# A change to a kernel

A Trainium2 kernel in Tile for eight cores. Each change is traced through the code before it is run; then its result is given, and at the end why.

## The inputs

From the reference program:

~~~python
kernel_name = 'mk_adj_resnorm_d4_adj_r2_f2ff0d'
~~~

The reference program's inputs, by name, type and shape, before any split over the cores:

~~~text
x: bfloat16 [8, 1024, 128]
adj: bfloat16 [1024, 1024]
L0_gnn_Wg0: bfloat16 [128, 128]
L0_gnn_bg0: bfloat16 [128]
L0_gnn_Wg1: bfloat16 [128, 128]
L0_gnn_bg1: bfloat16 [128]
L0_gnn_Wih: bfloat16 [4, 512, 128]
L0_gnn_Whh: bfloat16 [4, 512, 128]
L0_gnn_bih: bfloat16 [4, 512]
L0_gnn_bhh: bfloat16 [4, 512]
L1_gnn_w1_loop: bfloat16 [128, 128]
L1_gnn_w1_neigh: bfloat16 [128, 128]
L1_gnn_b1: bfloat16 [128]
L1_gnn_w2_loop: bfloat16 [128, 128]
L1_gnn_w2_neigh: bfloat16 [128, 128]
L1_gnn_b2: bfloat16 [128]
L2_gnn_W1: bfloat16 [256, 128]
L2_gnn_b1: bfloat16 [256]
L2_gnn_g1: bfloat16 [256]
L2_gnn_be1: bfloat16 [256]
L2_gnn_W2: bfloat16 [128, 256]
L2_gnn_b2: bfloat16 [128]
L2_gnn_g2: bfloat16 [128]
L2_gnn_be2: bfloat16 [128]
L3_gnn_W: bfloat16 [128, 128]
L3_gnn_a: bfloat16 [256, 1]
~~~

## The kernel

This version passes the check below. Parts that the changes do not touch are left out, as marked.

~~~python
import numpy as np
from concourse import bass, mybir
from concourse.masks import make_identity
from concourse.replica_groups import CoreAddress, get_dma_mask_from_physical, logical_to_physical_core_id
BF = mybir.dt.bfloat16
F32 = mybir.dt.float32
AF = mybir.ActivationFunctionType
OP = mybir.AluOpType
AX = mybir.AxisListType
ET = mybir.EngineType
RG = [list(range(8))]
EPS = 1e-5
FAST_LIMIT = 28.0
IF_ENGINES = [ET.PE, ET.Activation, ET.DVE]
def input_shard_spec():
    return {"x": (("core_a", "core_b", "hbm"), None, None)}
def kernel(tc, ins, outs):
    nc = tc.nc
    out = outs[0]
    V, S, G, T = nc.vector, nc.scalar, nc.gpsimd, nc.tensor
    def mm(o, l, r, start, stop):
        T.matmul(o, lhsT=l, rhs=r, start=start, stop=stop, skip_group_check=True)
    with tc.sbuf_pool(name="const", bufs=1) as cp, tc.sbuf_pool(name="work", bufs=2) as wp, tc.manual_schedule(engines={ET.PE, ET.Activation, ET.DVE}):
        banks = [tc.psum_pool(name="ps", bufs=8)]
        pools = [banks[0].__enter__()]
        def swap_pool(name, bufs):
            if banks[0] is not None:
                banks[0].__exit__(None, None, None)
            banks[0] = tc.psum_pool(name=name, bufs=bufs) if bufs else None
            pools[0] = banks[0].__enter__() if bufs else None
        def ps(shape, dtype=F32):
            return pools[0].tile(shape, dtype, tag="b", name="bank")
        def pair():
            return [ps([128, 4, 128]), ps([128, 4, 128])]
        ident = cp.tile([128, 128], BF, name="ident")
        make_identity(nc, ident[:])
        vrow = cp.tile([10, 128], BF, name="vrow")
        G.dma_start(out=vrow[0:1, :], in_=ins["L1_gnn_b1"].rearrange("(o h) -> o h", o=1))
        G.dma_start(out=vrow[1:2, :], in_=ins["L1_gnn_b2"].rearrange("(o h) -> o h", o=1))
        G.dma_start(out=vrow[2:4, :], in_=ins["L2_gnn_g1"].rearrange("(o h) -> o h", o=2))
        G.dma_start(out=vrow[4:6, :], in_=ins["L2_gnn_be1"].rearrange("(o h) -> o h", o=2))
        G.dma_start(out=vrow[6:7, :], in_=ins["L2_gnn_g2"].rearrange("(o h) -> o h", o=1))
        G.dma_start(out=vrow[7:8, :], in_=ins["L2_gnn_be2"].rearrange("(o h) -> o h", o=1))
        G.dma_start(out=vrow[8:10, :], in_=ins["L3_gnn_a"].rearrange("(o h) z -> o (h z)", o=2))
        x_tok = cp.tile([128, 8, 128], BF, name="x_tok")
        nc.sync.dma_start(out=x_tok[:], in_=ins["x"][0].rearrange("(p k) d -> p k d", k=8))
        wg0 = cp.tile([128, 128], BF, name="wg0")
        S.dma_start(out=wg0[:], in_=ins["L0_gnn_Wg0"][:, :])
        bgr = cp.tile([1, 1, 128], BF, name="bgr")
        S.dma_start(out=bgr[:, 0, :], in_=ins["L0_gnn_bg0"][:].rearrange("(o h) -> o h", o=1))
        adj = cp.tile([128, 8, 1024], BF, name="adj")
        adj_v = ins["adj"][:, :].rearrange("(p k) s -> p k s", k=8)
        for k in range(8):
            nc.sync.dma_start(out=adj[:, k, :], in_=adj_v[:, k, :])
        bg1 = cp.tile([128, 128], BF, name="bg1")
        S.dma_start(out=bg1[:], in_=ins["L0_gnn_bg1"][:].rearrange("(o h) -> o h", o=1).broadcast_to([128, 128]))
        wg1 = cp.tile([128, 128], BF, name="wg1")
        S.dma_start(out=wg1[:], in_=ins["L0_gnn_Wg1"][:, :])
        wih = cp.tile([128, 16, 128], BF, name="wih", tag="wih")
        nc.sync.dma_start(out=wih[:], in_=ins["L0_gnn_Wih"].rearrange("p (g h) d -> h (p g) d", h=128))
        whh = cp.tile([128, 12, 128], BF, name="whh")
        nc.sync.dma_start(out=whh[:], in_=ins["L0_gnn_Whh"][1:4].rearrange("p (g h) d -> h (p g) d", h=128))
        brow = cp.tile([128, 2048], BF, name="brow", tag="brow")
# ... lines 64 to 66 left out
        w1l = cp.tile([128, 128], BF, name="w1l")
        w1n = cp.tile([128, 128], BF, name="w1n")
        w2l = cp.tile([128, 128], BF, name="w2l")
        w2n = cp.tile([128, 128], BF, name="w2n")
        w1r = cp.tile([128, 2, 128], BF, name="w1r")
        w2r = cp.tile([128, 256], BF, name="w2r")
        wx = cp.tile([128, 128], BF, name="wx")
# ... lines 74 to 83 left out
        sel1 = cp.tile([48, 4], F32, name="sel1")
        sel1_d = nc.inline_tensor(w6.reshape(48, 4))
        nc.sync.dma_start(out=sel1[:], in_=sel1_d[:, :])
        w2 = np.tile(np.diag([-1 / 8, 1 / 8]).astype(np.float32), (8, 1))
        sel2 = cp.tile([16, 2], F32, name="sel2")
        sel2_d = nc.inline_tensor(w2)
        nc.sync.dma_start(out=sel2[:], in_=sel2_d[:, :])
        negm = cp.tile([128, 128], BF, name="negm")
        V.memset(negm[:], -1.0)
        onesm = cp.tile([128, 512], BF, name="onesm")
        V.memset(onesm[:], 1.0)
        bg4 = cp.tile([128, 4, 128], BF, name="bg4")
        V.memset(bg4[:], 0.0)
        epsc = cp.tile([128, 2], F32, name="epsc")
        V.memset(epsc[:, 0:1], EPS)
        V.memset(epsc[:, 1:2], 4 * EPS)
        cent = cp.tile([128, 128], BF, name="cent")
        V.tensor_scalar(out=cent[:], in0=ident[:], scalar1=-1.0 / 128, scalar2=None, op0=OP.add)
        ident3 = cp.tile([128, 128], BF, name="ident3")
        V.tensor_scalar(out=ident3[:], in0=ident[:], scalar1=3.0, scalar2=None, op0=OP.mult)
        cent4 = cp.tile([128, 4, 128], BF, name="cent4")
        for i in range(4):
            V.tensor_copy(out=cent4[:, i, :], in_=cent[:])
        onef = cp.tile([128, 128], F32, name="onef")
        V.memset(onef[:], 1.0)
        identf = cp.tile([128, 128], F32, name="identf")
        V.tensor_copy(out=identf[:], in_=ident[:])
        def evac(dst0, src0, dst1, src1):
            V.tensor_copy(out=dst0, in_=src0)
            S.activation(out=dst1, in_=src1, func=AF.Identity)
        dinvd = cp.tile([128, 1], F32, name="dinvd")
        V.memset(dinvd[:], 1.0)
        def preload(func, t):
            S.activation(out=t[:], in_=t[:], func=func, scale=0.0)
        preload(AF.Sigmoid, dinvd)
        def warm(n):
            warm_into(ps([128, 4, 128]), n)
        def warm_into(w_ps, n):
            for i in range(n):
                mm(w_ps[:], ident[:], onesm[:].rearrange("p (a b) -> p a b", a=4), True, True)
        def transpose_half(src, h):
            t_ps = ps([128, 4, 128], BF)
            for k in range(4):
                T.transpose(out=t_ps[:, k, :], in_=src[:, 4 * h + k, :], identity=ident[:])
            return t_ps
        def transpose_tok(src, name, e0=None):
            t = wp.tile([128, 8, 128], BF, name=name, tag="tT")
            p0, p1 = transpose_half(src, 0), transpose_half(src, 1)
            evac(t[:, 0:4, :], p0[:], t[:, 4:8, :], p1[:])
            return t
        xT = cp.tile([128, 8, 128], BF, name="xT")
        w_ps = ps([128, 4, 128])
        for i in range(18):
            mm(w_ps[:, 0, :], negm[:], negm[:], True, True)
        p0, p1 = transpose_half(x_tok, 0), transpose_half(x_tok, 1)
        evac(xT[:, 0:4, :], p0[:], xT[:, 4:8, :], p1[:])
        V.tensor_copy(out=bg4[0:1], in_=bgr[:].broadcast_to([1, 4, 128]))
        def dense_mm(srcT, w, brow_ap):
            z_ps = pair()
            if brow_ap is not None:
                for c in range(2):
                    mm(z_ps[c][:], onesm[:, 0:128], brow_ap, True, False)
            for k in range(8):
                mm(z_ps[k // 4][:, k % 4, :], srcT[:, k, :], w[:], brow_ap is None and k % 4 == 0, k % 4 == 3)
            return z_ps
        def evac_pair(z_ps, name, tag):
            z = wp.tile([128, 8, 128], BF, name=name, tag=tag)
            evac(z[:, 0:4, :], z_ps[0][:], z[:, 4:8, :], z_ps[1][:])
            return z
        adjT = cp.tile([128, 8, 1024], BF, name="adjT")
        adj_s = adj[:].rearrange("p k (q s) -> p k s q", s=8)
        def adj_tr(k, on_s=False):
            a_ps = ps([128, 8, 128], BF)
            for s in range(8):
                T.transpose(out=a_ps[:, s, :], in_=adj_s[:, k, s, :], identity=ident[:])
            dst = adjT[:, :, k * 128:(k + 1) * 128]
            if not on_s:
                V.tensor_copy(out=dst, in_=a_ps[:])
            else:
                S.activation(out=dst, in_=a_ps[:], func=AF.Identity)
        def adj_part(h_ps, z, c, ss, first=None, last=None):
            for s in ss:
                mm(h_ps[c][:], z[:, s, :], adjT[:, s, c * 512:(c + 1) * 512], s == first, s == last)
        def relu_evac(h_ps, dst, bias=None):
            if bias is None:
                V.tensor_scalar(out=dst[:, 0:4, :], in0=h_ps[0][:], scalar1=0.0, scalar2=None, op0=OP.max)
                S.activation(out=dst[:, 4:8, :], in_=h_ps[1][:], func=AF.Relu)
            else:
                V.tensor_scalar(out=dst[:, 0:4, :], in0=h_ps[0][:], scalar1=bias, scalar2=0.0, op0=OP.add, op1=OP.max)
                S.activation(out=dst[:, 4:8, :], in_=h_ps[1][:], func=AF.Relu, bias=bias)
        def adj_tr_split(k):
            for i in range(2):
                a_ps = ps([128, 4, 128], BF)
                for s in range(4):
                    T.transpose(out=a_ps[:, s, :], in_=adj_s[:, k, 4 * i + s, :], identity=ident[:])
                dst = adjT[:, 4 * i:4 * i + 4, k * 128:(k + 1) * 128]
                if i == 0:
                    V.tensor_copy(out=dst, in_=a_ps[:])
                else:
                    S.activation(out=dst, in_=a_ps[:], func=AF.Identity)
        wihT = cp.tile([128, 16, 128], BF, name="wihT", tag="wihT")
        whhT = cp.tile([128, 12, 128], BF, name="whhT")
        def tr_blocks(dst, src, lo, hi):
            t_ps = ps([128, 8, 128], BF)
            for j in range(lo, hi):
                T.transpose(out=t_ps[:, j - lo, :], in_=src[:, j, :], identity=ident[:])
            return lambda: V.tensor_copy(out=dst[:, lo:hi, :], in_=t_ps[:, 0:hi - lo, :])
        adj_tr(0)
        z0_ps = dense_mm(xT, wg0, bg4[:])
# ... lines 193 to 199 left out
        h1 = wp.tile([128, 8, 128], BF, name="h1", tag="h")
# ... lines 201 to 204 left out
        adj_part(h1_ps, z0, 0, range(6, 8), None, 7)
        V.tensor_scalar(out=h1[:, 0:4, :], in0=h1_ps[0][:], scalar1=0.0, scalar2=None, op0=OP.max)
        z1 = wp.tile([128, 8, 128], BF, name="z1", tag="z")
        z1_ps = pair()
        def z1_mm(c):
            for k in range(4 * c, 4 * c + 4):
                mm(z1_ps[c][:, k % 4, :], h1[:, k, :], wg1[:], k % 4 == 0, k % 4 == 3)
            V.tensor_tensor(out=z1[:, 4 * c:4 * c + 4, :], in0=z1_ps[c][:], in1=bg1[:].unsqueeze(1).broadcast_to([128, 4, 128]), op=OP.add)
        adj_part(h1_ps, z0, 1, range(0, 5), 0)
        z1_mm(0)
        adj_part(h1_ps, z0, 1, range(5, 8), None, 7)
        S.activation(out=h1[:, 4:8, :], in_=h1_ps[1][:], func=AF.Relu)
        h2_ps = [ps([128, 8, 64]), ps([128, 8, 64])]
        adjT_pk = adjT[:].rearrange("q s (k p) -> q s k p", k=8)
        def conv2(c, ss):
            for s in ss:
                mm(h2_ps[c][:], z1[:, s, :], adjT_pk[:, s, :, 64 * c:64 * c + 64], s == 0, s == 7)
        hT = cp.tile([128, 1024], BF, name="hT")
# ... lines 223 to 226 left out
        maskT = cp.tile([128, 8, 1024], BF, name="maskT")
        def masks(ks):
            for k in ks:
                V.tensor_scalar(out=maskT[:, k, :], in0=adjT[:, k, :], scalar1=0.0, scalar2=None, op0=OP.not_equal)
        rsum = cp.tile([128, 8], F32, name="rsum")
        csum = cp.tile([128, 8], F32, name="csum")
        def pool_sum(src, dst):
            a = cp.tile([128, 8, 512], F32, name="sumA", tag="att")
            b = cp.tile([128, 8, 256], F32, name="sumB", tag="mn")
            G.tensor_tensor(out=a[:], in0=src[:, :, 0:512], in1=src[:, :, 512:1024], op=OP.add)
            cur, oth, n = a, b, 512
            while n > 1:
                n //= 2
                o = oth[:, :, 0:n] if n > 1 else dst[:].unsqueeze(2)
                G.tensor_tensor(out=o, in0=cur[:, :, 0:n], in1=cur[:, :, n:2 * n], op=OP.add)
                cur, oth = oth, cur
        pool_sum(adj, rsum)
        pool_sum(adjT, csum)
        dgt = wp.tile([128, 8, 128], F32, name="dgt", tag="f4", bufs=1)
        for k in range(8):
            G.tensor_tensor(out=dgt[:, k, :], in0=adjT[:, k, k * 128:(k + 1) * 128], in1=ident[:], op=OP.mult)
        GI, GF, GG, GO = 0, 1, 2, 3
        def windows(hf, p):
            if p == 3:
                return (0, 170) if hf == 0 else (510, 171)
            return hf * 512, 512 // p
        def xview(hf, p, s):
            base, N = windows(hf, p)
            start = base + s
            return hT[:, start:start + p * (N - 1) + 1:p], N
        def part_bias(hf, p, s, fill=0):
            N = windows(hf, p)[1]
            if p == 1:
                t = {g: ps([128, 512]) for g in (GI, GG, GO)}
                dst = {g: t[g][:] for g in t}
            else:
                t = [ps([128, 2, 256]), ps([128, 2, 256])]
                dst = {g: t[g // 2][:, g % 2, 0:N] for g in range(4) if s or g != GF}
            for i in range(fill):
                mm(t[0][:], ident[:], onesm[:].rearrange("p (a b) -> p a b", a=2), True, True)
            for g in dst:
                b = (p - 1) * 4 + g
                mm(dst[g], brow[:, b * 128:(b + 1) * 128], onesm[:, 0:N], p == 1 or g in (GI, GG), False)
            return t, dst
        def part_x(hf, p, s, xt):
            xin, N = xview(hf, p, s)
            for g in xt[1]:
                b = (p - 1) * 4 + g
                mm(xt[1][g], wihT[:, b, :], xin, False, s == 0)
            return xt
        state = {}
        class Step:
            def __init__(self, hf, p, s, xt):
                self.hf, self.p, self.s = hf, p, s
                self.t, self.dst = xt
                self.xin, self.N = xview(hf, p, s)
                self.W = 512 if p == 1 else 256
                self.sfx = ("1" if p == 1 else "") + "ab"[hf]
                self.nb = 1 if p == 1 else 2
            def tile(self, name, two=False):
                return wp.tile([128, 2, self.W] if two else [128, self.W], BF, name=name + self.sfx, bufs=self.nb)
            def part_h(self):
                if self.s > 0:
                    for g in range(4):
                        mm(self.dst[g], whhT[:, (self.p - 2) * 4 + g, :], state[self.hf][1], False, True)
            def gates(self):
                N = self.N
                self.sg, self.gg = self.tile("sg", True), self.tile("gg")
                if self.s > 0:
                    S.activation(out=self.sg[:, :, 0:N], in_=self.t[0][:, :, 0:N], func=AF.Sigmoid)
                else:
                    S.activation(out=self.sg[:, 0, 0:N], in_=self.dst[GI], func=AF.Sigmoid)
                S.activation(out=self.gg[:, 0:N], in_=self.dst[GG], func=AF.Tanh)
            def out_gate(self):
                self.so = self.tile("so")
                S.activation(out=self.so[:, 0:self.N], in_=self.dst[GO], func=AF.Sigmoid)
            def cell(self):
                N = self.N
                self.c = self.tile("c")
                if self.s == 0:
                    V.tensor_tensor(out=self.c[:, 0:N], in0=self.sg[:, 0, 0:N], in1=self.gg[:, 0:N], op=OP.mult)
                else:
                    t1, t2 = self.tile("t1"), self.tile("t2")
                    V.tensor_tensor(out=t1[:, 0:N], in0=self.sg[:, 1, 0:N], in1=state[self.hf][0], op=OP.mult)
                    V.tensor_tensor(out=t2[:, 0:N], in0=self.sg[:, 0, 0:N], in1=self.gg[:, 0:N], op=OP.mult)
                    self.t12 = t1, t2
            def cell_sum(self):
                N = self.N
                if self.s > 0:
                    V.tensor_tensor(out=self.c[:, 0:N], in0=self.t12[0][:, 0:N], in1=self.t12[1][:, 0:N], op=OP.add)
            def tanh_c(self):
                self.th = self.tile("th")
                S.activation(out=self.th[:, 0:self.N], in_=self.c[:, 0:self.N], func=AF.Tanh)
            def hidden(self):
                N = self.N
                if self.s < self.p - 1:
                    hn = self.tile("hn")
                    V.tensor_tensor(out=hn[:, 0:N], in0=self.so[:, 0:N], in1=self.th[:, 0:N], op=OP.mult)
                    state[self.hf] = (self.c[:, 0:N], hn[:, 0:N])
                else:
                    V.tensor_tensor(out=self.xin, in0=self.so[:, 0:N], in1=self.th[:, 0:N], op=OP.mult)
        steps = [(p, s) for p in (1, 2, 3, 4) for s in range(p)]
        bias, xt = {}, {}
        def pre_bias(hf, i, fill=0):
            if i < len(steps):
                bias[hf, i] = part_bias(hf, *steps[i], fill)
        def pre_x(hf, i):
            if i < len(steps):
                xt[hf, i] = part_x(hf, *steps[i], bias[hf, i])
        def tr_gates(p):
            t_ps = ps([128, 8, 128], BF)
            for j in range(4):
                T.transpose(out=t_ps[:, j, :], in_=wih[:, (p - 1) * 4 + j, :], identity=ident[:])
            for j in range(4):
                T.transpose(out=t_ps[:, 4 + j, :], in_=whh[:, (p - 2) * 4 + j, :], identity=ident[:])
            return (lambda: V.tensor_copy(out=wihT[:, (p - 1) * 4:p * 4, :], in_=t_ps[:, 0:4, :]),
                    lambda: V.tensor_copy(out=whhT[:, (p - 2) * 4:(p - 1) * 4, :], in_=t_ps[:, 4:8, :]))
# ... lines 344 to 346 left out
        S.activation(out=hT_pk[:, :, 0:64], in_=h2_ps[0][:], func=AF.Relu)
        pre_x(0, 0)
        conv2(1, range(3, 8))
        A = Step(0, 1, 0, bias[0, 0])
# ... lines 351 to 354 left out
        V.tensor_scalar(out=hT_pk[:, :, 64:128], in0=h2_ps[1][:], scalar1=0.0, scalar2=None, op0=OP.max)
# ... lines 356 to 362 left out
        vcol = cp.tile([128, 10], F32, name="vcol")
        acol = cp.tile([128, 2], BF, name="acol")
        wT = cp.tile([128, 5, 128], BF, name="wT")
        B = Step(1, 1, 0, bias[1, 0])
# ... lines 367 to 373 left out
        x3 = tr_gates(3)
        pre_x(1, 1)
        pre_bias(0, 2)
        mid, end = {1: (x3[1],)}, {1: (x3[0],)}
        for i, (p, s) in list(enumerate(steps))[1:]:
            A, B = Step(0, p, s, bias[0, i]), Step(1, p, s, bias[1, i])
# ... lines 380 to 388 left out
            pre_bias(1, i + 1)
            if not last:
                pre_x(0, i + 1)
                if s > 0:
                    pre_x(1, i + 1)
            if s > 0:
                pre_bias(0, i + 2, 2 if last else 0)
            if i == 2:
                mid[3] = tr_gates(4)
            if i == 5:
                wt_ps = ps([128, 8, 128], BF)
                for t in range(2):
                    T.transpose(out=wt_ps[:, t, :], in_=w1r[:, t, :], identity=ident[:])
                    T.transpose(out=wt_ps[:, 2 + t, :], in_=w2r[:, t * 128:(t + 1) * 128], identity=ident[:])
                T.transpose(out=wt_ps[:, 4, :], in_=wx[:], identity=ident[:])
                T.transpose(out=wt_ps[:, 5, 0:10], in_=vrow[:], identity=ident[0:10, 0:10])
                mid[6] = (lambda: V.tensor_copy(out=wT[:], in_=wt_ps[:, 0:5, :]),
                          lambda: V.tensor_copy(out=vcol[:], in_=wt_ps[:, 5, 0:10]),
                          lambda: V.tensor_copy(out=acol[:], in_=wt_ps[:, 5, 8:10]))
            B.gates()
# ... lines 409 to 419 left out
            B.tanh_c()
            B.hidden()
            if last:
                pre_x(1, i + 1)
            for f in end.get(i, ()):
                f()
        preload(AF.Sqrt, dinvd)
        v1 = pair()
        for k in range(8):
            mm(v1[k // 4][:, k % 4, :], xT[:, k, :], cent[:], k % 4 == 0, False)
        def ln_scale(v_ps, eps):
            st = wp.tile([128, 4, 6], F32, name="ln_st")
            mv = wp.tile([128, 4, 2], F32, name="ln_mv")
            sv = wp.tile([128, 4], F32, name="ln_sv")
            sq = wp.tile([128, 128], BF, name="ln_sq")
            for k in range(4):
                V.bn_stats(out=st[:, k, :], in_=v_ps[0][:, k, :])
                S.activation(out=sq[:], in_=v_ps[1][:, k, :], func=AF.Square, scale=128.0 ** -0.5, accum_out=sv[:, k:k + 1])
            for k in range(4):
                V.bn_aggr(out=mv[:, k, :], in_=st[:, k, :])
            sd = wp.tile([128, 8], F32, name="ln_sd")
            S.activation(out=sd[:, 0:4], in_=mv[:, :, 1], func=AF.Sqrt, bias=eps)
            S.activation(out=sd[:, 4:8], in_=sv[:], func=AF.Sqrt, bias=eps)
            return sd
        def ln_apply(dst, v_ps, sd, num=None):
            rs = wp.tile([128, 8], F32, name="ln_rs")
            V.reciprocal(out=rs[:, 0:4], in_=sd[:, 0:4])
            V.reciprocal(out=rs[:, 4:8], in_=sd[:, 4:8])
            if num is not None:
                V.tensor_tensor(out=rs[:], in0=num[:], in1=rs[:], op=OP.mult)
            for k in range(4):
                V.tensor_scalar(out=dst[:, k, :], in0=v_ps[0][:, k, :], scalar1=rs[:, k:k + 1], scalar2=None, op0=OP.mult)
                S.activation(out=dst[:, 4 + k, :], in_=v_ps[1][:, k, :], func=AF.Copy, scale=rs[:, 4 + k:5 + k])
        SORD = (0, 4, 1, 5, 2, 6, 3, 7)
        def residual(res, idr):
            v_ps = pair()
            for c in range(2):
                mm(v_ps[c][:], idr[:], res[:, 4 * c:4 * c + 4, :], True, False)
            return v_ps
        def add_tok(v_ps, fT, rhs=None):
            for k in range(8):
                mm(v_ps[k // 4][:, k % 4, :], fT[:, k, :], cent[:] if rhs is None else rhs[:], False, k % 4 == 3)
        add_tok(v1, hT_pk)
        x1 = cp.tile([128, 8, 128], BF, name="x1")
        rs1 = ln_scale(v1, epsc[:, 0:1])
        ln_apply(x1, v1, rs1)
        warm(8)
        ax_ps = pair()
        adj_part(ax_ps, x1, 0, SORD[0:4], 0)
        wxT = wT[:, 4, :]
        wa_ps = ps([128, 2])
        mm(wa_ps[:], wxT, acol[:], True, True)
        wc_ps = ps([128, 128])
        mm(wc_ps[:], wxT, cent[:], True, True)
        wa = cp.tile([128, 2], BF, name="wa")
        V.tensor_copy(out=wa[:], in_=wa_ps[:])
        wc = cp.tile([128, 128], BF, name="wc")
        V.tensor_copy(out=wc[:], in_=wc_ps[:])
        waf = cp.tile([128, 2], F32, name="waf")
        V.tensor_copy(out=waf[:], in_=wa[:])
        wsq = cp.tile([128, 2], F32, name="wsq")
        V.tensor_tensor(out=wsq[:], in0=waf[:], in1=waf[:], op=OP.mult)
        adj_part(ax_ps, x1, 1, SORD[0:4], 0)
        n2_ps = ps([128, 2])
        mm(n2_ps[:], onef[:], wsq[:], True, True)
        okc = cp.tile([128, 4], F32, name="okc")
        V.tensor_reduce(out=okc[:, 0:1], in_=n2_ps[:], axis=AX.X, op=OP.max)
        V.tensor_scalar(out=okc[:, 0:1], in0=okc[:, 0:1], scalar1=FAST_LIMIT, scalar2=None, op0=OP.is_lt)
        wab = cp.tile([128, 3, 128], BF, name="wab")
        for i in range(2):
            V.tensor_scalar(out=wab[:, i, :], in0=onesm[:, 0:128], scalar1=waf[:, i:i + 1], scalar2=None, op0=OP.mult)
        V.tensor_scalar(out=wab[:, 2, :], in0=onesm[:, 0:128], scalar1=waf[:, 0:1], scalar2=0.2, op0=OP.mult, op1=OP.mult)
        bad = cp.tile([1, 1], mybir.dt.int32, name="bad")
        V.tensor_scalar(out=bad[:], in0=okc[0:1, 0:1], scalar1=-1.0, scalar2=1.0, op0=OP.mult, op1=OP.add)
        for i, f in ((1, 0.8), (2, -0.8), (3, 0.2)):
            V.tensor_scalar(out=okc[:, i:i + 1], in0=okc[:, 0:1], scalar1=f, scalar2=None, op0=OP.mult)
        adj_part(ax_ps, x1, 0, SORD[4:8], None, SORD[7])
        axT = wp.tile([128, 8, 128], BF, name="axT", tag="h")
        V.tensor_copy(out=axT[:, 0:4, :], in_=ax_ps[0][:])
        x1T = wp.tile([128, 8, 128], BF, name="x1T", tag="tT")
        p0, p1 = transpose_half(x1, 0), transpose_half(x1, 1)
        S.activation(out=x1T[:, 0:4, :], in_=p0[:], func=AF.Identity)
        V.tensor_copy(out=x1T[:, 4:8, :], in_=p1[:])
        g1_ps = pair()
        g1h = wp.tile([128, 8, 128], BF, name="g1h", tag="h")
        y2_ps = pair()
        y2 = wp.tile([128, 8, 128], BF, name="y2", tag="z")
        def dense1(c):
            mm(g1_ps[c][:], w1l[:], x1T[:, 4 * c:4 * c + 4, :], True, False)
            mm(g1_ps[c][:], w1n[:], axT[:, 4 * c:4 * c + 4, :], False, True)
        def dense2(c):
            for k in range(4 * c, 4 * c + 4):
                mm(y2_ps[c][:, k % 4, :], g1h[:, k, :], w2n[:], k % 4 == 0, k % 4 == 3)
        adj_part(ax_ps, x1, 1, SORD[4:6])
        dense1(0)
        adj_part(ax_ps, x1, 1, SORD[6:8], None, SORD[7])
        V.tensor_scalar(out=g1h[:, 0:4, :], in0=g1_ps[0][:], scalar1=vcol[:, 0:1], scalar2=0.0, op0=OP.add, op1=OP.max)
        S.activation(out=axT[:, 4:8, :], in_=ax_ps[1][:], func=AF.Identity)
        dense2(0)
        dense1(1)
        S.activation(out=g1h[:, 4:8, :], in_=g1_ps[1][:], func=AF.Relu, bias=vcol[:, 0:1])
        V.tensor_copy(out=y2[:, 0:4, :], in_=y2_ps[0][:])
        g2_ps = pair()
# ... lines 523 to 526 left out
        S.activation(out=y2[:, 4:8, :], in_=y2_ps[1][:], func=AF.Identity)
        dcol = cp.tile([128, 8], F32, name="dcol")
        deg = cp.tile([128, 8], F32, name="deg")
        dinv = cp.tile([128, 8], F32, name="dinv")
        dhi = wp.tile([128, 8, 128], BF, name="dhi", tag="dm", bufs=1)
        dib = cp.tile([128, 8, 128], BF, name="dib")
        mm(g2_ps[1][:], w2l[:], g1h[:, 4:8, :], True, False)
        V.tensor_reduce(out=dcol[:], in_=dgt[:], axis=AX.X, op=OP.add)
        V.tensor_tensor(out=deg[:], in0=rsum[:], in1=csum[:], op=OP.add)
        V.scalar_tensor_tensor(out=deg[:], in0=deg[:], scalar=1.0, in1=dcol[:], op0=OP.add, op1=OP.subtract)
        S.activation(out=dinv[:], in_=deg[:], func=AF.Sqrt)
        V.reciprocal(out=dinv[:], in_=dinv[:])
        for k in range(4):
            V.tensor_scalar(out=dhi[:, k, :], in0=ident[:], scalar1=dinv[:, k:k + 1], scalar2=None, op0=OP.mult)
            S.activation(out=dhi[:, 4 + k, :], in_=ident[:], func=AF.Copy, scale=dinv[:, 4 + k:5 + k])
        adj_part(g2_ps, y2, 1, range(0, 4))
        adj_part(g2_ps, y2, 0, range(4, 8), None, 7)
        adj_part(g2_ps, y2, 1, range(4, 8), None, 7)
        v2 = residual(x1, ident3)
        g2h = wp.tile([128, 8, 128], BF, name="g2h", tag="h")
        relu_evac(g2_ps, g2h, vcol[:, 1:2])
        add_tok(v2, g2h)
        rs2 = ln_scale(v2, epsc[:, 1:2])
        xs = wp.tile([128, 8, 128], BF, name="xs", tag="z")
        d_ps = pair()
        for c in range(2):
            mm(d_ps[c][:], onesm[:, 0:128], dhi[:, 4 * c:4 * c + 4, :], True, True)
        warm(6)
        ln_apply(xs, v2, rs2, dinv)
        x2 = cp.tile([128, 8, 128], BF, name="x2")
        ln_apply(x2, v2, rs2)
        for c in range(2):
            S.activation(out=dib[:, 4 * c:4 * c + 4, :], in_=d_ps[c][:], func=AF.Identity)
        ag_ps = pair()
        adj_part(ag_ps, xs, 0, SORD[0:4], 0)
        adj_part(ag_ps, xs, 1, SORD[0:4], 0)
        for c in range(2):
            adj_part(ag_ps, xs, c, SORD[4:8])
            for j in range(4):
                k = c * 4 + j
                mm(ag_ps[c][:, j, :], xs[:, k, :], ident[:], False, j == 3)
        agT = wp.tile([128, 8, 128], BF, name="agT", tag="z")
        for c in range(2):
            V.tensor_tensor(out=agT[:, 4 * c:4 * c + 4, :], in0=ag_ps[c][:], in1=dib[:, 4 * c:4 * c + 4, :], op=OP.mult)
        yb = {}
        for c in range(2):
            for t in range(2):
                yb[t, c] = ps([128, 512])
                mm(yb[t, c][:], wT[:, 2 * 0 + t, :], agT[:, 4 * c:4 * c + 4, :], True, True)
        warm(6)
        def exchange(stat, n, sel, m, name, ks, nwarm):
            t_ps = ps([8, 128])
            T.transpose(out=t_ps[0:n, :], in_=stat[:], identity=identf[:])
            mine = wp.tile([n, 128], F32, name=name + "m", bufs=1)
            V.tensor_copy(out=mine[:], in_=t_ps[0:n, :])
            every = wp.tile([8 * n, 128], F32, name=name + "e", bufs=1)
            with tc.collective(replica_groups=RG, shared_outs=[every[:]], sems=1) as cc:
                (recv,) = cc.sems
                inc = cc.remote_dma_broadcast_einops(every[:], mine[:], remote_sem=recv, repeat="R p f -> S (R p) f")
                cc.wait_inc(recv, inc, acquire=[every[:]])
            masks(ks)
            warm(nwarm)
            r_ps = ps([128, m])
            mm(r_ps[:], every[:], sel[:], True, True)
            return r_ps
        def bn_scale_shift(r_ps, nt, gam, bet, name):
            m2 = wp.tile([128, nt], F32, name=name + "q")
            nm = wp.tile([128, nt], F32, name=name + "r")
            S.activation(out=m2[:], in_=r_ps[:, 0:nt], func=AF.Square)
            V.tensor_copy(out=nm[:], in_=r_ps[:, 0:nt])
            var = wp.tile([128, nt], F32, name=name + "v")
            for t in range(nt):
                V.scalar_tensor_tensor(out=var[:, t:t + 1], in0=r_ps[:, nt + t:nt + t + 1], scalar=m2[:, t:t + 1], in1=m2[:, t:t + 1], op0=OP.max, op1=OP.subtract)
            S.activation(out=var[:], in_=var[:], func=AF.Sqrt, bias=epsc[:, 0:1])
            V.reciprocal(out=var[:], in_=var[:])
            sc = wp.tile([128, nt], F32, name=name + "s")
            V.tensor_tensor(out=sc[:], in0=gam, in1=var[:], op=OP.mult)
            sh = wp.tile([128, nt], F32, name=name + "h")
            for t in range(nt):
                V.scalar_tensor_tensor(out=sh[:, t:t + 1], in0=nm[:, t:t + 1], scalar=sc[:, t:t + 1], in1=bet[:, t:t + 1], op0=OP.mult, op1=OP.add)
            return sc, sh
        st1 = wp.tile([128, 6], F32, name="st1", bufs=1)
        b6 = wp.tile([128, 2, 6], F32, name="b6", bufs=1)
        jk = wp.tile([128, 512], BF, name="jk", bufs=1)
        for c in range(2):
            S.activation(out=jk[:], in_=yb[0, c][:], func=AF.Identity, accum_out=st1[:, 2 + 2 * c:3 + 2 * c])
            S.activation(out=jk[:], in_=yb[0, c][:], func=AF.Square, accum_out=st1[:, 3 + 2 * c:4 + 2 * c])
            V.bn_stats(out=b6[:, c, :], in_=yb[1, c][:])
        V.bn_aggr(out=st1[:, 0:2], in_=b6[:])
        V.scalar_tensor_tensor(out=st1[:, 1:2], in0=st1[:, 0:1], scalar=st1[:, 0:1], in1=st1[:, 1:2], op0=OP.mult, op1=OP.add)
        nbe = wp.tile([128, 2], F32, name="nbe", bufs=1)
        V.tensor_copy(out=nbe[:, 0:1], in_=vcol[:, 4:5])
        V.tensor_scalar(out=nbe[:, 1:2], in0=vcol[:, 5:6], scalar1=-1.0, scalar2=None, op0=OP.mult)
        bad_v = nc.values_load(bad[0:1, 0:1], engines=IF_ENGINES, min_val=0, max_val=1)
        r1 = exchange(st1, 6, sel1, 4, "ex1", range(0, 4), 5)
        warm(6)
        sc1, sh1 = bn_scale_shift(r1, 2, vcol[:, 2:4], nbe[:], "b1")
        hb = cp.tile([128, 2, 1024], BF, name="hb", tag="wih")
        q2_ps = pair()
        for c in range(2):
            cs = slice(c * 512, (c + 1) * 512)
            S.activation(out=hb[:, 0, cs], in_=yb[0, c][:], func=AF.Relu, scale=sc1[:, 0:1], bias=sh1[:, 0:1])
            V.tensor_scalar(out=hb[:, 1, cs], in0=yb[1, c][:], scalar1=sc1[:, 1:2], scalar2=sh1[:, 1:2], op0=OP.mult, op1=OP.max)
            for t in range(2):
                mm(q2_ps[c][:], wT[:, 2 * 1 + t, :], hb[:, t, cs], t == 0, t == 1)
        st2 = wp.tile([128, 2], F32, name="st2", bufs=1)
        c6 = wp.tile([128, 2, 6], F32, name="c6", bufs=1)
        q2 = wp.tile([128, 8, 128], BF, name="q2", tag="z")
        for c in range(2):
            V.bn_stats(out=c6[:, c, :], in_=q2_ps[c][:])
            S.activation(out=q2[:, 4 * c:4 * c + 4, :], in_=q2_ps[c][:], func=AF.Identity)
        V.bn_aggr(out=st2[:], in_=c6[:])
        V.scalar_tensor_tensor(out=st2[:, 1:2], in0=st2[:, 0:1], scalar=st2[:, 0:1], in1=st2[:, 1:2], op0=OP.mult, op1=OP.add)
        v3 = residual(x2, ident)
        r2 = exchange(st2, 2, sel2, 2, "ex2", range(4, 8), 5)
        warm(5)
        sc2, sh2 = bn_scale_shift(r2, 1, vcol[:, 6:7], vcol[:, 7:8], "b2")
        csc = wp.tile([128, 128], BF, name="csc", bufs=1)
        V.tensor_scalar(out=csc[:], in0=cent[:], scalar1=sc2[:], scalar2=None, op0=OP.mult)
        shb = wp.tile([128, 128], BF, name="shb", bufs=1)
        S.activation(out=shb[:], in_=onesm[:, 0:128], func=AF.Copy, scale=sh2[:])
        for c in range(2):
            for k in range(4 * c, 4 * c + 4):
                mm(v3[c][:, k % 4, :], q2[:, k, :], csc[:], False, False)
            mm(v3[c][:], shb[:], cent4[:], False, True)
        x3 = cp.tile([128, 8, 128], BF, name="x3")
        rs3 = ln_scale(v3, epsc[:, 0:1])
        warm(9)
        ln_apply(x3, v3, rs3)
        preload(AF.Exp, dinvd)
        banks[0].__exit__(None, None, None)
        banks[0] = None
        n_pool = tc.psum_pool(name="num", bufs=4)
        n_p = n_pool.__enter__()
        n_ps = [n_p.tile([128, 2, 129], F32, tag="b", name="num") for i in range(4)]
        swap_pool("psx", 4)
        x3T = wp.tile([128, 8, 128], BF, name="x3T", tag="tT")
        for c in range(2):
            t_ps = transpose_half(x3, c)
            V.tensor_copy(out=x3T[:, 4 * c:4 * c + 4, :], in_=t_ps[:])
        swap_pool("", 0)
        with tc.If(bad_v == 1):
            swap_pool("psb", 4)
            s_ps = ps([128, 8, 2])
            for k in range(8):
                mm(s_ps[:, k, :], x3T[:, k, :], wa[:], True, True)
            sc = wp.tile([128, 8, 2], F32, name="sc", bufs=1)
            V.tensor_copy(out=sc[:], in_=s_ps[:])
            maskN = cp.tile([128, 8, 1024], BF, name="maskN", tag="mn")
            for k in range(8):
                V.tensor_scalar(out=maskN[:, k, :], in0=adj[:, k, :], scalar1=0.0, scalar2=-1e30, op0=OP.is_equal, op1=OP.mult)
            s2b_ps = pair()
            s2b = wp.tile([128, 1024], BF, name="s2b", bufs=1)
            s2b_n = s2b[:].rearrange("h (p k) -> h k p", k=8)
            for c in range(2):
                mm(s2b_ps[c][:], wab[:, 1, :], x3T[:, 4 * c:4 * c + 4, :], True, True)
                S.activation(out=s2b_n[:, 4 * c:4 * c + 4, :], in_=s2b_ps[c][:], func=AF.Identity)
            sc02 = wp.tile([128, 8], F32, name="sc02", bufs=1)
            V.tensor_scalar(out=sc02[:], in0=sc[:, :, 1], scalar1=0.2, scalar2=None, op0=OP.mult)
            mx = wp.tile([128, 8], F32, name="mx", bufs=1)
            for k in range(8):
                junk = wp.tile([128, 1024], BF, name="junk", tag="uf", bufs=5)
                V.tensor_tensor_reduce(out=junk[:], in0=s2b[:], in1=maskN[:, k, :], scale=1.0, scalar=-3.0e38, op0=OP.add, op1=OP.max, accum_out=mx[:, k:k + 1])
            zz = wp.tile([128, 8], F32, name="zz", bufs=1)
            V.tensor_tensor(out=zz[:], in0=mx[:], in1=sc[:, :, 0], op=OP.add)
            mr = wp.tile([128, 8], F32, name="mr", bufs=1)
            V.scalar_tensor_tensor(out=mr[:], in0=zz[:], scalar=0.2, in1=zz[:], op0=OP.mult, op1=OP.max)
            dm = wp.tile([128, 8, 128], BF, name="dm", tag="dm", bufs=1)
            for k in range(8):
                V.tensor_scalar(out=dm[:, k, :], in0=ident[:], scalar1=mr[:, k:k + 1], scalar2=None, op0=OP.mult)
            rows = {}
            for w in (0, 2):
                for c in range(2):
                    r_ps = ps([128, 512])
                    mm(r_ps[:], wab[:, w, :], x3T[:, 4 * c:4 * c + 4, :], True, False)
                    mm(r_ps[:], negm[:], dm[:, c * 4:(c + 1) * 4, :], False, True)
                    rows[w, c] = r_ps
            for j in range(8):
                u = wp.tile([128, 1024], BF, name="u", tag="uf", bufs=5)
                v = wp.tile([128, 1024], BF, name="v", tag="uf", bufs=5)
                for c in range(2):
                    cs = slice(512 * c, 512 * c + 512)
                    S.activation(out=u[:, cs], in_=rows[0, c][:], func=AF.Exp, bias=sc[:, j, 1:2])
                    S.activation(out=v[:, cs], in_=rows[2, c][:], func=AF.Exp, bias=sc02[:, j:j + 1])
                V.tensor_tensor(out=u[:], in0=u[:], in1=v[:], op=OP.max)
                V.tensor_scalar(out=u[:], in0=u[:], scalar1=1e30, scalar2=None, op0=OP.min)
                V.tensor_tensor(out=maskT[:, j, :], in0=u[:], in1=maskT[:, j, :], op=OP.mult)
            swap_pool("", 0)
        swap_pool("psa", 4)
        s1_ps = pair()
        mm(s1_ps[0][:], wab[:, 0, :], x3T[:, 0:4, :], True, True)
        s_ps = ps([128, 8, 2])
        for k in range(8):
            mm(s_ps[:, k, :], x3T[:, k, :], wa[:], True, True)
        mm(s1_ps[1][:], wab[:, 0, :], x3T[:, 4:8, :], True, True)
        cj = wp.tile([128, 8], F32, name="cj", bufs=1)
        ncj = wp.tile([128, 8], F32, name="ncj", bufs=1)
        bj = wp.tile([128, 8], F32, name="bj", bufs=1)
        ri = wp.tile([128, 8, 128], BF, name="ri", bufs=1)
        whx = wp.tile([128, 8, 129], BF, name="whx", bufs=1)
        whc = wp.tile([128, 8, 129], BF, name="whc", bufs=1)
        S.activation(out=ri[:, 0:4, :], in_=s1_ps[0][:], func=AF.Exp, scale=okc[:, 2:3])
        S.activation(out=cj[:], in_=s_ps[:, :, 1], func=AF.Exp, scale=okc[:, 1:2])
        S.activation(out=ri[:, 4:8, :], in_=s1_ps[1][:], func=AF.Exp, scale=okc[:, 2:3])
        S.activation(out=bj[:], in_=s_ps[:, :, 1], func=AF.Exp, scale=okc[:, 3:4])
        wh_ps = dense_mm(x3T, wc, None)
        warm(5)
        att = cp.tile([128, 8, 1024], BF, name="att", tag="att")
        ri_f = ri[:].rearrange("p k q -> p (k q)")
        PARTS = ((0, 6), (6, 8))
        ACT_J = ((4, 6), ())
        POOL_J = ((0, 3), (0, 3, 5))
        def whx_tile(k):
            S.activation(out=whx[:, k, 0:128], in_=wh_ps[k // 4][:, k % 4, :], func=AF.Copy, scale=bj[:, k:k + 1])
        x4 = cp.tile([128, 8, 128], BF, name="x4")
        rden = wp.tile([128, 8], F32, name="rden", bufs=1)
        v4 = wp.tile([128, 8, 128], F32, name="v4", tag="f4", bufs=1)
        ss4 = wp.tile([128, 8], F32, name="ss4", bufs=1)
        rs4 = wp.tile([128, 8], F32, name="rs4", bufs=1)
        CHUNKS = ((0, 2), (2, 4), (4, 6), (6, 8))
        ev = [cp.tile([128, 7, 128 * (hi - lo)], BF, name="ev%d" % lo, tag=t) for (lo, hi), t in zip(CHUNKS, ("ev", "ev2", "brow", "wihT"))]
        out_v = out.rearrange("r (p k) d -> p r (k d)", k=8)
        def route(arm, src_rank, dst_rank):
            first = arm.logical - arm.logical % 8
            a = logical_to_physical_core_id(first + src_rank, arm.node_id_4)
            b = logical_to_physical_core_id(first + dst_rank, arm.node_id_4)
            return CoreAddress.from_physical(b), get_dma_mask_from_physical(a, b)
# ... lines 754 to 767 left out
        def max_tile(part, j, u, lo, hi):
            V.tensor_scalar(out=u[:, lo:hi], in0=ri_f[:, part + lo:part + hi], scalar1=cj[:, j:j + 1], scalar2=None, op0=OP.max)
        def num_mm(part, j, src, w, first, last):
            for k in range(*PARTS[part]):
                mm(n_ps[k // 2][:, k % 2, :], src[:, j, k * 128:(k + 1) * 128], w[:, j, :], first and k % 2 == 0, last and k % 2 == 1)
        def att_part(part, order, pe_order, hooks={}):
# ... lines 774 to 776 left out
            def product(j):
                E = G if j in POOL_J[part] else V
                E.tensor_tensor(out=att[:, j, base:base + n], in0=us[j][:, 0:n], in1=maskT[:, j, base:base + n], op=OP.mult)
            for j in ACT_J[part]:
                us[j] = wp.tile([128, 768], BF, name="ua", bufs=1, tag={4: "sg1a", 6: "sg1b"}[j])
# ... lines 782 to 785 left out
            for i, j in enumerate(order):
                if j not in ACT_J[part]:
                    us[j] = wp.tile([128, 768], BF, name="uf", bufs=5)
# ... lines 789 to 805 left out
        def norm_sums(lo, hi):
            for i in range(lo // 2, hi // 2):
                V.reciprocal(out=rden[:, 2 * i:2 * i + 2], in_=n_ps[i][:, :, 128])
            for k in range(lo, hi):
                V.scalar_tensor_tensor(out=v4[:, k, :], in0=n_ps[k // 2][:, k % 2, 0:128], scalar=rden[:, k:k + 1], in1=x3[:, k, :], op0=OP.mult, op1=OP.add)
                sq = wp.tile([128, 128], BF, name="ln_sq")
                S.activation(out=sq[:], in_=v4[:, k, :], func=AF.Square, scale=128.0 ** -0.5, accum_out=ss4[:, k:k + 1])
            S.activation(out=rs4[:, lo:hi], in_=ss4[:, lo:hi], func=AF.Sqrt, bias=epsc[:, 0:1])
        def norm_apply(lo, hi, on_v):
            V.reciprocal(out=rs4[:, lo:hi], in_=rs4[:, lo:hi])
            for k in range(lo, hi):
                if k in on_v:
                    V.tensor_scalar(out=x4[:, k, :], in0=v4[:, k, :], scalar1=rs4[:, k:k + 1], scalar2=None, op0=OP.mult)
                else:
                    S.activation(out=x4[:, k, :], in_=v4[:, k, :], func=AF.Copy, scale=rs4[:, k:k + 1])
# ... lines 821 to 830 left out
            def mid():
                norm_apply(0, 4, (0,))
                norm_sums(4, 6)
# ... lines 834 to 843 left out
~~~

## The check

Each version is built for the chip and then run in the instruction-level simulator with its race detector on. The run must end, and the outputs must be finite and agree with the reference within bounds. A version can fail by a data race, a semaphore race, a deadlock, NaN or inf, wrong values, a read of memory that it has not written, or a refusal by the build. The simulator fills memory that was never written with NaN and refuses most reads of bytes that still belong to an earlier tile. Tile gives a tile its slot at its first write; tiles of one tag take their slots in the order in which the code first writes them, while other ready work may be reordered; a deadlock over slots is found when the kernel is built.

## Change 1, to the kernel above

~~~diff
--- before.py
+++ after.py
@@ -1,3 +1,4 @@
+from functools import partial
 import numpy as np
 from concourse import bass, mybir
 from concourse.masks import make_identity
@@ -230,7 +231,8 @@
                 V.tensor_scalar(out=maskT[:, k, :], in0=adjT[:, k, :], scalar1=0.0, scalar2=None, op0=OP.not_equal)
         rsum = cp.tile([128, 8], F32, name="rsum")
         csum = cp.tile([128, 8], F32, name="csum")
-        def pool_sum(src, dst):
+        sum_rest = []
+        def pool_sum(src, dst, later):
             a = cp.tile([128, 8, 512], F32, name="sumA", tag="att")
             b = cp.tile([128, 8, 256], F32, name="sumB", tag="mn")
             G.tensor_tensor(out=a[:], in0=src[:, :, 0:512], in1=src[:, :, 512:1024], op=OP.add)
@@ -238,10 +240,14 @@
             while n > 1:
                 n //= 2
                 o = oth[:, :, 0:n] if n > 1 else dst[:].unsqueeze(2)
-                G.tensor_tensor(out=o, in0=cur[:, :, 0:n], in1=cur[:, :, n:2 * n], op=OP.add)
+                step = partial(G.tensor_tensor, out=o, in0=cur[:, :, 0:n], in1=cur[:, :, n:2 * n], op=OP.add)
+                if n < later:
+                    sum_rest.append(step)
+                else:
+                    step()
                 cur, oth = oth, cur
-        pool_sum(adj, rsum)
-        pool_sum(adjT, csum)
+        pool_sum(adj, rsum, 0)
+        pool_sum(adjT, csum, 64)
         dgt = wp.tile([128, 8, 128], F32, name="dgt", tag="f4", bufs=1)
         for k in range(8):
             G.tensor_tensor(out=dgt[:, k, :], in0=adjT[:, k, k * 128:(k + 1) * 128], in1=ident[:], op=OP.mult)
@@ -423,10 +429,11 @@
                 pre_x(1, i + 1)
             for f in end.get(i, ()):
                 f()
-        preload(AF.Sqrt, dinvd)
         v1 = pair()
         for k in range(8):
             mm(v1[k // 4][:, k % 4, :], xT[:, k, :], cent[:], k % 4 == 0, False)
+        def rsqrt(out, v, eps):
+            G.tensor_scalar(out=out, in0=v, scalar1=eps, scalar2=-0.5, op0=OP.add, op1=OP.pow)
         def ln_scale(v_ps, eps):
             st = wp.tile([128, 4, 6], F32, name="ln_st")
             mv = wp.tile([128, 4, 2], F32, name="ln_mv")
@@ -437,19 +444,19 @@
                 S.activation(out=sq[:], in_=v_ps[1][:, k, :], func=AF.Square, scale=128.0 ** -0.5, accum_out=sv[:, k:k + 1])
             for k in range(4):
                 V.bn_aggr(out=mv[:, k, :], in_=st[:, k, :])
-            sd = wp.tile([128, 8], F32, name="ln_sd")
-            S.activation(out=sd[:, 0:4], in_=mv[:, :, 1], func=AF.Sqrt, bias=eps)
-            S.activation(out=sd[:, 4:8], in_=sv[:], func=AF.Sqrt, bias=eps)
-            return sd
-        def ln_apply(dst, v_ps, sd, num=None):
-            rs = wp.tile([128, 8], F32, name="ln_rs")
-            V.reciprocal(out=rs[:, 0:4], in_=sd[:, 0:4])
-            V.reciprocal(out=rs[:, 4:8], in_=sd[:, 4:8])
+            rs = [wp.tile([128, 4], F32, name="ln_rs%d" % c) for c in range(2)]
+            rsqrt(rs[0][:], mv[:, :, 1], eps)
+            rsqrt(rs[1][:], sv[:], eps)
+            return rs
+        def ln_apply(dst, v_ps, rs, num=None):
             if num is not None:
-                V.tensor_tensor(out=rs[:], in0=num[:], in1=rs[:], op=OP.mult)
+                rn = [wp.tile([128, 4], F32, name="ln_rn%d" % c) for c in range(2)]
+                for c in range(2):
+                    V.tensor_tensor(out=rn[c][:], in0=num[:, 4 * c:4 * c + 4], in1=rs[c][:], op=OP.mult)
+                rs = rn
             for k in range(4):
-                V.tensor_scalar(out=dst[:, k, :], in0=v_ps[0][:, k, :], scalar1=rs[:, k:k + 1], scalar2=None, op0=OP.mult)
-                S.activation(out=dst[:, 4 + k, :], in_=v_ps[1][:, k, :], func=AF.Copy, scale=rs[:, 4 + k:5 + k])
+                V.tensor_scalar(out=dst[:, k, :], in0=v_ps[0][:, k, :], scalar1=rs[0][:, k:k + 1], scalar2=None, op0=OP.mult)
+                S.activation(out=dst[:, 4 + k, :], in_=v_ps[1][:, k, :], func=AF.Copy, scale=rs[1][:, k:k + 1])
         SORD = (0, 4, 1, 5, 2, 6, 3, 7)
         def residual(res, idr):
             v_ps = pair()
@@ -462,7 +469,10 @@
         add_tok(v1, hT_pk)
         x1 = cp.tile([128, 8, 128], BF, name="x1")
         rs1 = ln_scale(v1, epsc[:, 0:1])
+        for f in sum_rest:
+            f()
         ln_apply(x1, v1, rs1)
+        preload(AF.Exp, dinvd)
         warm(8)
         ax_ps = pair()
         adj_part(ax_ps, x1, 0, SORD[0:4], 0)
@@ -534,8 +544,7 @@
         V.tensor_reduce(out=dcol[:], in_=dgt[:], axis=AX.X, op=OP.add)
         V.tensor_tensor(out=deg[:], in0=rsum[:], in1=csum[:], op=OP.add)
         V.scalar_tensor_tensor(out=deg[:], in0=deg[:], scalar=1.0, in1=dcol[:], op0=OP.add, op1=OP.subtract)
-        S.activation(out=dinv[:], in_=deg[:], func=AF.Sqrt)
-        V.reciprocal(out=dinv[:], in_=dinv[:])
+        rsqrt(dinv[:], deg[:], 0.0)
         for k in range(4):
             V.tensor_scalar(out=dhi[:, k, :], in0=ident[:], scalar1=dinv[:, k:k + 1], scalar2=None, op0=OP.mult)
             S.activation(out=dhi[:, 4 + k, :], in_=ident[:], func=AF.Copy, scale=dinv[:, 4 + k:5 + k])
@@ -589,22 +598,19 @@
             r_ps = ps([128, m])
             mm(r_ps[:], every[:], sel[:], True, True)
             return r_ps
-        def bn_scale_shift(r_ps, nt, gam, bet, name):
+        def bn_rs(r_ps, nt, gam, name):
             m2 = wp.tile([128, nt], F32, name=name + "q")
-            nm = wp.tile([128, nt], F32, name=name + "r")
             S.activation(out=m2[:], in_=r_ps[:, 0:nt], func=AF.Square)
-            V.tensor_copy(out=nm[:], in_=r_ps[:, 0:nt])
+            ng = wp.tile([128, nt], F32, name=name + "r")
+            V.tensor_tensor(out=ng[:], in0=r_ps[:, 0:nt], in1=gam, op=OP.mult)
             var = wp.tile([128, nt], F32, name=name + "v")
             for t in range(nt):
                 V.scalar_tensor_tensor(out=var[:, t:t + 1], in0=r_ps[:, nt + t:nt + t + 1], scalar=m2[:, t:t + 1], in1=m2[:, t:t + 1], op0=OP.max, op1=OP.subtract)
-            S.activation(out=var[:], in_=var[:], func=AF.Sqrt, bias=epsc[:, 0:1])
-            V.reciprocal(out=var[:], in_=var[:])
-            sc = wp.tile([128, nt], F32, name=name + "s")
-            V.tensor_tensor(out=sc[:], in0=gam, in1=var[:], op=OP.mult)
-            sh = wp.tile([128, nt], F32, name=name + "h")
-            for t in range(nt):
-                V.scalar_tensor_tensor(out=sh[:, t:t + 1], in0=nm[:, t:t + 1], scalar=sc[:, t:t + 1], in1=bet[:, t:t + 1], op0=OP.mult, op1=OP.add)
-            return sc, sh
+            rs = wp.tile([128, nt], F32, name=name + "i")
+            rsqrt(rs[:], var[:], epsc[:, 0:1])
+            return rs, ng
+        def bn_shift(sh, rs, ng, bet, t):
+            V.scalar_tensor_tensor(out=sh[:, t:t + 1], in0=ng[:, t:t + 1], scalar=rs[:, t:t + 1], in1=bet[:, t:t + 1], op0=OP.mult, op1=OP.add)
         st1 = wp.tile([128, 6], F32, name="st1", bufs=1)
         b6 = wp.tile([128, 2, 6], F32, name="b6", bufs=1)
         jk = wp.tile([128, 512], BF, name="jk", bufs=1)
@@ -620,7 +626,12 @@
         bad_v = nc.values_load(bad[0:1, 0:1], engines=IF_ENGINES, min_val=0, max_val=1)
         r1 = exchange(st1, 6, sel1, 4, "ex1", range(0, 4), 5)
         warm(6)
-        sc1, sh1 = bn_scale_shift(r1, 2, vcol[:, 2:4], nbe[:], "b1")
+        rs_1, ng1 = bn_rs(r1, 2, vcol[:, 2:4], "b1")
+        sh1 = wp.tile([128, 2], F32, name="b1h")
+        sc1 = wp.tile([128, 2], F32, name="b1s")
+        V.tensor_tensor(out=sc1[:], in0=vcol[:, 2:4], in1=rs_1[:], op=OP.mult)
+        for t in range(2):
+            bn_shift(sh1, rs_1, ng1, nbe, t)
         hb = cp.tile([128, 2, 1024], BF, name="hb", tag="wih")
         q2_ps = pair()
         for c in range(2):
@@ -640,9 +651,11 @@
         v3 = residual(x2, ident)
         r2 = exchange(st2, 2, sel2, 2, "ex2", range(4, 8), 5)
         warm(5)
-        sc2, sh2 = bn_scale_shift(r2, 1, vcol[:, 6:7], vcol[:, 7:8], "b2")
+        rs_2, ng2 = bn_rs(r2, 1, vcol[:, 6:7], "b2")
+        sh2 = wp.tile([128, 1], F32, name="b2h")
         csc = wp.tile([128, 128], BF, name="csc", bufs=1)
-        V.tensor_scalar(out=csc[:], in0=cent[:], scalar1=sc2[:], scalar2=None, op0=OP.mult)
+        V.tensor_scalar(out=csc[:], in0=cent[:], scalar1=rs_2[:], scalar2=vcol[:, 6:7], op0=OP.mult, op1=OP.mult)
+        bn_shift(sh2, rs_2, ng2, vcol[:, 7:8], 0)
         shb = wp.tile([128, 128], BF, name="shb", bufs=1)
         S.activation(out=shb[:], in_=onesm[:, 0:128], func=AF.Copy, scale=sh2[:])
         for c in range(2):
@@ -653,18 +666,17 @@
         rs3 = ln_scale(v3, epsc[:, 0:1])
         warm(9)
         ln_apply(x3, v3, rs3)
-        preload(AF.Exp, dinvd)
+        x3T = wp.tile([128, 8, 128], BF, name="x3T", tag="tT")
+        t3 = [ps([128, 4, 128], BF) for c in range(2)]
+        for k in SORD:
+            T.transpose(out=t3[k // 4][:, k % 4, :], in_=x3[:, k, :], identity=ident[:])
+        for c in range(2):
+            V.tensor_copy(out=x3T[:, 4 * c:4 * c + 4, :], in_=t3[c][:])
         banks[0].__exit__(None, None, None)
         banks[0] = None
         n_pool = tc.psum_pool(name="num", bufs=4)
         n_p = n_pool.__enter__()
         n_ps = [n_p.tile([128, 2, 129], F32, tag="b", name="num") for i in range(4)]
-        swap_pool("psx", 4)
-        x3T = wp.tile([128, 8, 128], BF, name="x3T", tag="tT")
-        for c in range(2):
-            t_ps = transpose_half(x3, c)
-            V.tensor_copy(out=x3T[:, 4 * c:4 * c + 4, :], in_=t_ps[:])
-        swap_pool("", 0)
         with tc.If(bad_v == 1):
             swap_pool("psb", 4)
             s_ps = ps([128, 8, 2])
~~~

### Trace

1. The hunks, in order.
- Import of `partial`: a host-side name.
- `pool_sum(src, dst, later)`: steps with `n < later` go into `sum_rest`. Tags `att` and `mn` in `cp`, outputs `rsum` and `csum`.
- `preload(AF.Sqrt, dinvd)` removed; new `rsqrt` on GpSimd.
- `ln_scale` returns a list of two `[128, 4]` tiles, `ln_rs0` and `ln_rs1`; `ln_apply` takes that list and may build `ln_rn0` and `ln_rn1`.
- `sum_rest` is run after the first `ln_scale`; `preload(AF.Exp, dinvd)` is moved there.
- `dinv` comes from `rsqrt(dinv[:], deg[:], 0.0)`.
- `bn_scale_shift` is split into `bn_rs` and `bn_shift`, with two new call sites.
- The x3 transposes move into the eight-slot pool `ps`; the pool `psx` and its closing `swap_pool("", 0)` disappear.

2. Does the deferred reduction cover every level once? For `adj`, `later` is 0, so no n is below it and all levels 256 to 1 run at once. For `adjT`, the first add writes `a[0:512]`. Then n=256 writes b from a, n=128 writes a from b, n=64 writes b from a; 64 < 64 is false, so all three run. n=32 is deferred and writes a from b; n=16 writes b, n=8 a, n=4 b, n=2 a, and n=1 writes `dst[:].unsqueeze(2)` from a. That is six deferred steps. `cur, oth = oth, cur` also runs for deferred steps, so the alternation holds. `partial` evaluates its slices when it is built, so the later rebinding of `n`, `cur` and `oth` does not reach them. The list runs once, in order.

3. Do the deferred steps still own a and b? Both slots have one buffer. The second `sumA` is first written by the immediate 512-wide add, after the first call's accesses are all in the program; `sumB` likewise at n=256. The next printed writers are `maskN` (tag `mn`, inside the If) and `att` (tag `att`), both far after `for f in sum_rest`. So the release follows the deferred accesses, and no tile needed by those steps waits on a later one. Steps between the two places use other tags in the printed lines.

4. Is `csum` written before it is read? `V.tensor_tensor(out=deg[:], in0=rsum[:], in1=csum[:], op=OP.add)` stands well after the loop over `sum_rest`, so the read-after-write is tracked. GpSimd is absent from the `manual_schedule` set and may reorder ready work, but each step depends on the previous one through a and b. The Trainium skill's GPSIMD page warns that consecutive Pool instructions are no barrier between Q7 cores; these reductions are along the free axis, so core k reads only the 16 partitions that it wrote.

5. Are the operands of `rsqrt` legal for GpSimd? The danger is PSUM, which GpSimd cannot access. The inputs are `mv[:, :, 1]`, `sv`, `deg` and `var`: all `wp` or `cp` tiles in SBUF. `eps` is `epsc[:, 0:1]` or `epsc[:, 1:2]`, F32 `[128, 1]`, written by memset; for `dinv` it is the immediate 0.0. `mv[:, :, 1]` is `[128, 4]` with a step of two, and the output is `[128, 4]`. The Trainium skill does not say whether `pow` is available on GpSimd; it describes the engine as programmable cores. That remains a small residual risk.

6. Does the value agree? (v + eps)^-0.5 replaces 1/sqrt(v + eps). For `v2` eps is 4·EPS as before. `deg` is the row sum plus the column sum plus one minus the diagonal, the same argument as before. `var` is max(r, m2) - m2, hence never negative, and eps is added. No new zero or negative base arises from these lines.

7. `ln_apply` indexing. Previously column k served bank 0 and 4+k served bank 1; now `rs[0][:, k]` and `rs[1][:, k]`, with `rs[0]` from `mv` (bank 0, VectorE) and `rs[1]` from `sv` (bank 1, ScalarE). For `num`, `num[:, 4 * c:4 * c + 4]` multiplies `rs[c]` into fresh `rn` tiles, so `rs2` is intact for the second call, `ln_apply(x2, v2, rs2)`. Overwriting in place would have spoiled x2; it does not occur.

8. Can the engines wait in a ring? VectorE issues `bn_aggr`, GpSimd takes `mv`, VectorE then waits for `rs`. ScalarE's `accum_out` fills `sv` before the second `rsqrt`. The deferred sums depend only on adjT. For `dinv`, GpSimd waits for `deg`, which waits for `csum` and `dgt`, both earlier GpSimd work. The new slots have two buffers and three successive uses at most, each third use after the first one's readers. No ring appears. The growth is a few small padded tiles.

9. `preload(AF.Exp, dinvd)` computes exp(0)=1 in place on an initialised column. The removed Sqrt preload supplied no printed consumer that remains: the Sqrt activations of `ln_scale` go with it. The remaining Sqrt in `norm_sums` relies on table loads that the compiler places, not on this preload.

10. `bn_rs` algebra. Old: sc = gam·rs, sh = nm·sc + bet. New: ng = nm·gam, sh = ng·rs + bet, the same product. For b1, t=0 and t=1 use gam columns 2 and 3 and `nbe` columns 0 and 1; `sc1` is rebuilt explicitly as `vcol[:, 2:4]` times `rs_1`. For b2, `csc` is cent·rs_2·vcol[:, 6:7]; both pointer scalars are F32, which meets the same-dtype rule. `ng` has one PSUM input and one SBUF input, which is allowed. ScalarE's Square and VectorE's product read one bank, both through the tile `r_ps`; Tile serialises any same-bank pair of two engines within a tile. `sh2` is written by `bn_shift` before `shb` reads it.

11. The moved transposes. `t3` takes two slots of the eight-slot tag. Order 0, 4, 1, 5, 2, 6, 3, 7 first writes t3[0], then t3[1], each 1 KiB per partition. Every slice 0 to 3 of both is written before the copies, which are traced after the loop. While transpose 7 writes t3[1], the first copy can read only t3[0], in another bank. Each transpose reads x3 after its `ln_apply` writer. Slots come free: v3's last reader is `ln_apply`, and the `warm(9)` tile is followed by nothing that holds it.

12. Pool bookkeeping without `psx`. `banks[0].__exit__` closes `ps`, then `banks[0] = None`, and `num` takes four banks. In the If, `swap_pool("psb", 4)` finds None, skips the exit and opens four: 4+4=8. Its end closes it, and `psa` opens four again. No `ps()` call falls between the closing and the next opening, so the stale `pools[0]` is unused. `x3T` (tag `tT`, two buffers) is written before the If, and its name serves all later readers.

13. `att_part` and the sending code are partly left out, but no name that they are shown to use is renamed. The riskiest access is the deferred half of the `adjT` sum, whose one-buffer slots stay occupied longer; it closes with `for f in sum_rest: f()` placed before `deg`, `maskN` and `att`. Second is the `x3T` move, closed by the None state of `banks[0]`. The residue is the availability of `pow` on GpSimd. No fault was found, so the forecast is a pass.

Verdict before the run: it passes the check (chance of passing: 87 in 100).

### Result

The version was refused by the build.

~~~text
AssertionError: tensor_scalar on nc.gpsimd: op0=add and op1=pow must each be one of bypass, add, subtract, mult, max, min, is_equal, is_gt, is_ge, is_le, is_lt, the Pool engine's TENSOR_SCALAR op set (neuron-cc: NCC_IXCG966 "Instruction engine check failed (Pool)"; a bit-vector op pair is a Vector-engine-only form there, NCC_IBIR766). not_equal and the bit-vector ops run on nc.vector.tensor_scalar; divide, pow, mod and abs_max on neither engine's tensor_scalar
~~~

## Trying a fix

The message refuses a `tensor_scalar` on `nc.gpsimd` with op0=add and op1=pow. Change 1 brings in that pair with the one line in `rsqrt`: `G.tensor_scalar(out=out, in0=v, scalar1=eps, scalar2=-0.5, op0=OP.add, op1=OP.pow)`. Steps 5 and 13 left it open as a risk. All callers share the line: `ln_scale`, `dinv` and `bn_rs`. Its last clause also bars pow from VectorE's `tensor_scalar`, so moving the call is no cure. A repair has to supply (v + eps)^-0.5 from permitted operations, without returning to the removed Sqrt and reciprocal pairs. Since x^-0.5 = exp(-0.5 ln x), two ScalarE activations do so. The Trainium skill's ScalarE page puts exp and ln together in one table set. Mending the helper mends every caller; no other printed line uses pow.

~~~diff
--- before.py
+++ after.py
@@ -434,5 +434,6 @@
             mm(v1[k // 4][:, k % 4, :], xT[:, k, :], cent[:], k % 4 == 0, False)
         def rsqrt(out, v, eps):
-            G.tensor_scalar(out=out, in0=v, scalar1=eps, scalar2=-0.5, op0=OP.add, op1=OP.pow)
+            S.activation(out=out, in_=v, func=AF.Ln, bias=eps)
+            S.activation(out=out, in_=out, func=AF.Exp, scale=-0.5)
         def ln_scale(v_ps, eps):
             st = wp.tile([128, 4, 6], F32, name="ln_st")
~~~

No pow remains, and each `rsqrt` becomes `Ln` with bias `eps` followed by `Exp` with scale -0.5 on the same fp32 tile. No tile or PSUM slot is added, and ScalarE waits on the same producers as the old Sqrt did, so no new ring of waits arises. The risks are the accuracy of two table functions, small beside bf16 rounding, the immediate bias 0.0 for `dinv`, and a second fault that the refusal hid in the moved sums or transposes. Chance of passing: 84 in 100.

The patched version passed the check.

The run confirms that the patched version builds and that its outputs agree with the reference; it was not run on a chip. The patch cures the fault, since `pow` is gone. It gives up the part of the change that put the root on GpSimd: each `rsqrt` is now two ScalarE activations, while VectorE's reciprocals there stay removed. The run does not show which table set the build picked for `Ln` and `Exp`.

## Why change 1 failed

The deciding rule comes from the build's message alone: both operations of a `tensor_scalar` on GpSimd must be in that instruction's own set. The first operation of the pair, the add, is in it, so the second alone fails. Before the change these roots were formed by `AF.Sqrt` on ScalarE and `V.reciprocal`, so no power operation reached the check. Which caller stopped the build is not named; likely it was the first in program order, in the first `ln_scale`.

On a chip. The build refuses this version, so no program exists and nothing reaches a chip.

The trace in hindsight. Step 5 went wrong. It asked whether the operands of `rsqrt` are legal for GpSimd, checked memory and shapes, and then leaned on the engine being programmable cores. Programmable cores do not imply that the instruction accepts every `AluOpType`. An unsettled operation, used on every path through `rsqrt`, was left as a "small residual risk", and step 13 carried it into a forecast of a pass.

The printed code gave a warning: apart from `norm_sums` and the left-out lines, which the change does not touch, the earlier kernel's roots were the ones that the change replaced, and its printed `G.tensor_tensor` calls use only add and mult. No printed line of that kernel used `OP.pow`. The rule itself is printed only in the build's message; before the run, knowledge of the build's operation set was needed to settle it.

The patched version passed with the rest of the change as it stood, and no second fault showed.

To carry over. When a change moves an operation to GpSimd's `tensor_scalar`, check each of `op0` and `op1` against that instruction's permitted set, besides the operands' memory; `pow` is refused there and on the Vector engine's `tensor_scalar`.
